# GRU node phase: reordered prefetch of hidden-gate rows, chain sums and table3 stores on the sync queue, and a deferred receiver wait on the vector engine

A Trainium2 kernel in raw Bass, reviewed for correctness before it was run.

## The reference

~~~python
import numpy as np
import jax
import jax.numpy as jnp
def _softmax(x, axis=-1):
    return jax.nn.softmax(x, axis=axis)
def _gelu(x):
    return jax.nn.gelu(x, approximate=True)
def _silu(x):
    return jax.nn.silu(x)
def _sigmoid(x):
    return jax.nn.sigmoid(x)
def _layernorm(x, axis=-1, eps=1e-05):
    m = jnp.mean(x, axis=axis, keepdims=True)
    v = jnp.var(x, axis=axis, keepdims=True)
    return (x - m) / jnp.sqrt(v + eps)
def _scatter_add(tgt, idx, src, axis=0):
    return tgt.at[idx].add(src)
def _segment_sum(src, seg, n):
    return jax.ops.segment_sum(src, seg, n)
kernel_name = 'mk_gnn_preln_d4_gnn_r32_011265'
def setup_inputs(seed: int=0):
    np.random.seed(seed)
    _w = jnp.asarray
    def _rec_inputs():
        import jax
        import jax.numpy as jnp
        _gk = jax.random.key(seed)
        x = -0.0003713 + 1 * jax.random.normal(jax.random.fold_in(_gk, 1), (3125, 256), jnp.float32)
        _s = jax.random.randint(jax.random.fold_in(_gk, 2), (25000,), 0, 3125, jnp.int32)
        _d = jax.random.randint(jax.random.fold_in(_gk, 3), (25000,), 0, 3125, jnp.int32)
        _loop = jnp.arange(3125, dtype=jnp.int32)
        src = jnp.concatenate([_s, _d, _loop])
        dst = jnp.concatenate([_d, _s, _loop])
        _o = jnp.argsort(dst, stable=True)
        src = src[_o]
        dst = dst[_o]
        edge_attr_10 = jax.random.uniform(jax.random.fold_in(_gk, 12), (53125, 10), jnp.float32, 0.0, 1)
        edge_attr_4 = 0.00109026 + 0.999989 * jax.random.normal(jax.random.fold_in(_gk, 13), (53125, 4), jnp.float32)
        edge_attr_64 = 0.000279952 + 1.00013 * jax.random.normal(jax.random.fold_in(_gk, 14), (53125, 64), jnp.float32)
        return (x, src, dst, edge_attr_10, edge_attr_4, edge_attr_64)
    x, src, dst, edge_attr_10, edge_attr_4, edge_attr_64 = _rec_inputs()
    def _L0_gnn_setup():
        import jax, jax.numpy as jnp
        import numpy as np
        N = 50000
        E = 25000
        IN, HID, OUT = (256, 512, 256)
        key = jax.random.key(seed)
        ks = jax.random.split(key, 8)
        x = jax.random.normal(ks[0], (N, IN), dtype=jnp.float32)
        edge_index = jax.random.randint(ks[1], (2, E), 0, N, dtype=jnp.int64)
        def lin(k, fan_out, fan_in):
            s = 1.0 / np.sqrt(fan_in)
            return jax.random.uniform(k, (fan_out, fan_in), jnp.float32, -s, s)
        return {'x': x, 'edge_index': edge_index, 'W1l': lin(ks[2], HID, IN), 'b1': jnp.zeros((HID,), jnp.float32), 'W1r': lin(ks[3], HID, IN), 'W2l': lin(ks[4], OUT, HID), 'b2': jnp.zeros((OUT,), jnp.float32), 'W2r': lin(ks[5], OUT, HID)}
    _L0_gnn_all = _L0_gnn_setup()
    _L0_gnn_in = {k: v for k, v in _L0_gnn_all.items() if k in ('W1l', 'b1', 'W1r', 'W2l', 'b2', 'W2r')}
    del _L0_gnn_all
    def _L1_gnn_setup():
        import jax, jax.numpy as jnp
        import numpy as np
        N, E, H, ED = (625, 10000, 256, 64)
        key = jax.random.key(seed)
        ks = jax.random.split(key, 12)
        def init_w(k, shape, fan_in):
            return (jax.random.normal(k, shape, jnp.float32) / np.sqrt(fan_in)).astype(jnp.float32)
        h = jax.random.normal(ks[0], (N, H), jnp.float32)
        edge_indices = jax.random.randint(ks[1], (2, E), 0, N, jnp.int32)
        edge_attr = jax.random.normal(ks[2], (E, ED), jnp.float32)
        din = 2 * H + ED
        W1 = init_w(ks[3], (H, din), din)
        b1 = jnp.zeros((H,), jnp.float32)
        W2 = init_w(ks[4], (H, H), H)
        b2 = jnp.zeros((H,), jnp.float32)
        W_ih = init_w(ks[5], (3 * H, H), H)
        b_ih = jnp.zeros((3 * H,), jnp.float32)
        W_hh = init_w(ks[6], (3 * H, H), H)
        b_hh = jnp.zeros((3 * H,), jnp.float32)
        return {'h': h, 'edge_indices': edge_indices, 'edge_attr': edge_attr, 'W1': W1, 'b1': b1, 'W2': W2, 'b2': b2, 'W_ih': W_ih, 'b_ih': b_ih, 'W_hh': W_hh, 'b_hh': b_hh}
    _L1_gnn_all = _L1_gnn_setup()
    _L1_gnn_in = {k: v for k, v in _L1_gnn_all.items() if k in ('W1', 'b1', 'W2', 'b2', 'W_ih', 'b_ih', 'W_hh', 'b_hh')}
    del _L1_gnn_all
    def _L2_gnn_setup():
        import jax, jax.numpy as jnp
        import numpy as np
        N = 3125
        E = 50000
        D = 256
        BN_EPS = 1e-05
        key = jax.random.key(seed)
        ks = jax.random.split(key, 6)
        node_feats = jax.random.normal(ks[0], (N, D), dtype=jnp.float32)
        src = jax.random.randint(ks[1], (E,), 0, N, dtype=jnp.int64)
        dst = jax.random.randint(ks[2], (E,), 0, N, dtype=jnp.int64)
        eps = jnp.zeros((1,), dtype=jnp.float32)
        W1 = jax.random.normal(ks[3], (D, 2 * D), dtype=jnp.float32) * (1.0 / np.sqrt(D))
        b1 = jnp.zeros((2 * D,), dtype=jnp.float32)
        W2 = jax.random.normal(ks[4], (2 * D, D), dtype=jnp.float32) * (1.0 / np.sqrt(2 * D))
        b2 = jnp.zeros((D,), dtype=jnp.float32)
        gamma = jnp.ones((D,), dtype=jnp.float32)
        beta = jnp.zeros((D,), dtype=jnp.float32)
        return {'node_feats': node_feats, 'src': src, 'dst': dst, 'eps': eps, 'W1': W1, 'b1': b1, 'W2': W2, 'b2': b2, 'gamma': gamma, 'beta': beta}
    _L2_gnn_all = _L2_gnn_setup()
    _L2_gnn_in = {k: v for k, v in _L2_gnn_all.items() if k in ('eps', 'W1', 'b1', 'W2', 'b2', 'gamma', 'beta')}
    del _L2_gnn_all
    def _L3_gnn_setup():
        import jax, jax.numpy as jnp
        import numpy as np
        MUL = 64
        N_NODES = 50000
        N_EDGES = 25000
        NUM_NEIGHBORS = 16.0
        SILU_NORM = 1.679177
        key = jax.random.key(seed)
        ks = jax.random.split(key, 9)
        node_in = jax.random.normal(ks[0], (N_NODES, 4 * MUL), dtype=jnp.float32)
        edge_src = jax.random.randint(ks[1], (N_EDGES,), 0, N_NODES)
        edge_dst = jax.random.randint(ks[2], (N_EDGES,), 0, N_NODES)
        edge_attr = jax.random.normal(ks[3], (N_EDGES, 4), dtype=jnp.float32)
        edge_len_emb = jax.random.uniform(ks[4], (N_EDGES, 10), dtype=jnp.float32)
        w_00_0 = jax.random.normal(ks[5], (MUL, MUL), dtype=jnp.float32)
        w_11_0 = jax.random.normal(ks[6], (MUL, MUL), dtype=jnp.float32)
        w_01_1 = jax.random.normal(ks[7], (MUL, MUL), dtype=jnp.float32)
        w_10_1 = jax.random.normal(ks[8], (MUL, MUL), dtype=jnp.float32)
        kf = jax.random.split(jax.random.fold_in(key, 1), 2)
        fc_w1 = jax.random.normal(kf[0], (10, 64), dtype=jnp.float32)
        fc_w2 = jax.random.normal(kf[1], (64, 1), dtype=jnp.float32)
        return {'node_in': node_in, 'edge_attr': edge_attr, 'edge_len_emb': edge_len_emb, 'w_00_0': w_00_0, 'w_11_0': w_11_0, 'w_01_1': w_01_1, 'w_10_1': w_10_1, 'fc_w1': fc_w1, 'fc_w2': fc_w2, 'edge_src': edge_src, 'edge_dst': edge_dst}
    _L3_gnn_all = _L3_gnn_setup()
    _L3_gnn_in = {k: v for k, v in _L3_gnn_all.items() if k in ('w_00_0', 'w_11_0', 'w_01_1', 'w_10_1', 'fc_w1', 'fc_w2')}
    del _L3_gnn_all
    return {'x': x, 'src': src, 'dst': dst, 'edge_attr_10': edge_attr_10, 'edge_attr_4': edge_attr_4, 'edge_attr_64': edge_attr_64, 'L0_gnn_W1l': _L0_gnn_in['W1l'], 'L0_gnn_b1': _L0_gnn_in['b1'], 'L0_gnn_W1r': _L0_gnn_in['W1r'], 'L0_gnn_W2l': _L0_gnn_in['W2l'], 'L0_gnn_b2': _L0_gnn_in['b2'], 'L0_gnn_W2r': _L0_gnn_in['W2r'], 'L1_gnn_W1': _L1_gnn_in['W1'], 'L1_gnn_b1': _L1_gnn_in['b1'], 'L1_gnn_W2': _L1_gnn_in['W2'], 'L1_gnn_b2': _L1_gnn_in['b2'], 'L1_gnn_W_ih': _L1_gnn_in['W_ih'], 'L1_gnn_b_ih': _L1_gnn_in['b_ih'], 'L1_gnn_W_hh': _L1_gnn_in['W_hh'], 'L1_gnn_b_hh': _L1_gnn_in['b_hh'], 'L2_gnn_eps': _L2_gnn_in['eps'], 'L2_gnn_W1': _L2_gnn_in['W1'], 'L2_gnn_b1': _L2_gnn_in['b1'], 'L2_gnn_W2': _L2_gnn_in['W2'], 'L2_gnn_b2': _L2_gnn_in['b2'], 'L2_gnn_gamma': _L2_gnn_in['gamma'], 'L2_gnn_beta': _L2_gnn_in['beta'], 'L3_gnn_w_00_0': _L3_gnn_in['w_00_0'], 'L3_gnn_w_11_0': _L3_gnn_in['w_11_0'], 'L3_gnn_w_01_1': _L3_gnn_in['w_01_1'], 'L3_gnn_w_10_1': _L3_gnn_in['w_10_1'], 'L3_gnn_fc_w1': _L3_gnn_in['fc_w1'], 'L3_gnn_fc_w2': _L3_gnn_in['fc_w2']}
def reference(x, src, dst, edge_attr_10, edge_attr_4, edge_attr_64, L0_gnn_W1l, L0_gnn_b1, L0_gnn_W1r, L0_gnn_W2l, L0_gnn_b2, L0_gnn_W2r, L1_gnn_W1, L1_gnn_b1, L1_gnn_W2, L1_gnn_b2, L1_gnn_W_ih, L1_gnn_b_ih, L1_gnn_W_hh, L1_gnn_b_hh, L2_gnn_eps, L2_gnn_W1, L2_gnn_b1, L2_gnn_W2, L2_gnn_b2, L2_gnn_gamma, L2_gnn_beta, L3_gnn_w_00_0, L3_gnn_w_11_0, L3_gnn_w_01_1, L3_gnn_w_10_1, L3_gnn_fc_w1, L3_gnn_fc_w2):
    import jax
    import jax.numpy as jnp
    def _L0_gnn_ref(x, edge_index, W1l, b1, W1r, W2l, b2, W2r):
        import jax, jax.numpy as jnp
        import numpy as np
        N = 50000
        E = 25000
        IN, HID, OUT = (256, 512, 256)
        src, dst = (edge_index[0], edge_index[1])
        n = x.shape[0]
        deg = jax.ops.segment_sum(jnp.ones((src.shape[0],), x.dtype), dst, num_segments=n)
        inv_deg = 1.0 / jnp.maximum(deg, 1.0)
        def sage(h, Wl, b, Wr):
            agg = jax.ops.segment_sum(h[src], dst, num_segments=n) * inv_deg[:, None]
            return agg @ Wl.T + b + h @ Wr.T
        h = jax.nn.relu(sage(x, W1l, b1, W1r))
        z = sage(h, W2l, b2, W2r)
        return z
    def _L1_gnn_ref(h, edge_indices, edge_attr, W1, b1, W2, b2, W_ih, b_ih, W_hh, b_hh):
        import jax, jax.numpy as jnp
        import numpy as np
        N, E, H, ED = (625, 10000, 256, 64)
        row, col = (edge_indices[0], edge_indices[1])
        edge_in = jnp.concatenate([h[row], h[col], edge_attr], axis=-1)
        msg = jax.nn.relu(edge_in @ W1.T + b1) @ W2.T + b2
        agg = jax.ops.segment_sum(msg, row, num_segments=h.shape[0])
        gx = agg @ W_ih.T + b_ih
        gh = h @ W_hh.T + b_hh
        xr, xz, xn = jnp.split(gx, 3, axis=-1)
        hr, hz, hn = jnp.split(gh, 3, axis=-1)
        r = jax.nn.sigmoid(xr + hr)
        z = jax.nn.sigmoid(xz + hz)
        n = jnp.tanh(xn + r * hn)
        h_new = (1.0 - z) * n + z * h
        return h_new
    def _L2_gnn_ref(node_feats, src, dst, eps, W1, b1, W2, b2, gamma, beta):
        import jax, jax.numpy as jnp
        import numpy as np
        N = 3125
        E = 50000
        D = 256
        BN_EPS = 1e-05
        n = node_feats.shape[0]
        neigh = jax.ops.segment_sum(node_feats[src], dst, num_segments=n)
        h = (1.0 + eps) * node_feats + neigh
        h = jax.nn.relu(h @ W1 + b1) @ W2 + b2
        mean = jnp.mean(h, axis=0)
        var = jnp.mean(jnp.square(h - mean), axis=0)
        h = (h - mean) * jax.lax.rsqrt(var + BN_EPS) * gamma + beta
        return h
    def _L3_gnn_ref(node_in, edge_attr, edge_len_emb, w_00_0, w_11_0, w_01_1, w_10_1, fc_w1, fc_w2, edge_src, edge_dst):
        import jax, jax.numpy as jnp
        import numpy as np
        MUL = 64
        N_NODES = 50000
        N_EDGES = 25000
        NUM_NEIGHBORS = 16.0
        SILU_NORM = 1.679177
        src = node_in[edge_src]
        s0 = src[:, :MUL]
        s1 = src[:, MUL:].reshape(-1, MUL, 3)
        a0 = edge_attr[:, 0:1]
        a1 = edge_attr[:, 1:4]
        alpha = np.float32(1.0 / np.sqrt(2.0 * MUL))
        inv_sqrt3 = np.float32(1.0 / np.sqrt(3.0))
        out0 = alpha * (jnp.einsum('ei,io->eo', s0 * a0, w_00_0) + inv_sqrt3 * jnp.einsum('eim,em,io->eo', s1, a1, w_11_0))
        out1 = alpha * (jnp.einsum('ei,io,em->eom', s0, w_01_1, a1) + jnp.einsum('eim,io->eom', s1 * a0[:, :, None], w_10_1))
        msg_ang = jnp.concatenate([out0, out1.reshape(-1, 3 * MUL)], axis=1)
        h = jax.nn.silu(edge_len_emb @ fc_w1 / np.float32(np.sqrt(10.0))) * np.float32(SILU_NORM)
        msg_rad = h @ fc_w2 / np.float32(np.sqrt(64.0))
        messages = msg_ang * msg_rad
        agg = jax.ops.segment_sum(messages, edge_dst, num_segments=node_in.shape[0])
        return agg / np.float32(np.sqrt(NUM_NEIGHBORS))
    edge_index = jnp.stack([src, dst])
    h = jnp.maximum(_layernorm(x, axis=-1), 0.0)
    x = x + _L0_gnn_ref(h, edge_index, L0_gnn_W1l, L0_gnn_b1, L0_gnn_W1r, L0_gnn_W2l, L0_gnn_b2, L0_gnn_W2r)
    h = jnp.maximum(_layernorm(x, axis=-1), 0.0)
    x = x + _L1_gnn_ref(h, edge_index, edge_attr_64, L1_gnn_W1, L1_gnn_b1, L1_gnn_W2, L1_gnn_b2, L1_gnn_W_ih, L1_gnn_b_ih, L1_gnn_W_hh, L1_gnn_b_hh)
    h = jnp.maximum(_layernorm(x, axis=-1), 0.0)
    x = x + _L2_gnn_ref(h, src, dst, L2_gnn_eps, L2_gnn_W1, L2_gnn_b1, L2_gnn_W2, L2_gnn_b2, L2_gnn_gamma, L2_gnn_beta)
    h = jnp.maximum(_layernorm(x, axis=-1), 0.0)
    x = x + _L3_gnn_ref(h, edge_attr_4, edge_attr_10, L3_gnn_w_00_0, L3_gnn_w_11_0, L3_gnn_w_01_1, L3_gnn_w_10_1, L3_gnn_fc_w1, L3_gnn_fc_w2, src, dst)
    return x
_drawn_inputs = setup_inputs
def setup_inputs(seed=0):
    import zlib
    import numpy as np
    out = dict(_drawn_inputs(seed))
    spreads = {'L0_gnn_b1': (0.0, 0.1),
     'L0_gnn_b2': (0.0, 0.1),
     'L1_gnn_b1': (0.0, 0.1),
     'L1_gnn_b2': (0.0, 0.1),
     'L1_gnn_b_ih': (0.0, 0.53),
     'L1_gnn_b_hh': (0.0, 0.693),
     'L2_gnn_b1': (0.0, 0.8),
     'L2_gnn_b2': (0.0, 0.8),
     'L2_gnn_gamma': (1.0, 0.2),
     'L2_gnn_beta': (0.0, 0.1)}
    factors = {}
    for name, (base, spread) in spreads.items():
        noise = np.random.default_rng([zlib.crc32(name.encode()), seed]).standard_normal(out[name].shape)
        drawn = base * np.exp(spread * noise) if base else spread * noise
        out[name] = jnp.asarray(drawn.astype(out[name].dtype))
    for name, factor in factors.items():
        out[name] = (out[name] * factor).astype(out[name].dtype)
    return out
~~~

## The kernel before

This version passed the check below.

Parts that the change does not touch are left out, as marked.

~~~python
from contextlib import ExitStack
import concourse.bass as bass
from concourse import mybir
F32 = mybir.dt.float32
I32 = mybir.dt.int32
ALU = mybir.AluOpType
ACT = mybir.ActivationFunctionType
AX = mybir.AxisListType
ds = bass.ds
P = 128
N_NODES = 3125
N_EDGES = 53125
D = 256
H = 512
MUL = 64
ED = 64
RAD = 10
NT = -(-N_NODES // P)
NP = NT * P
LAST = N_NODES - (NT - 1) * P
GT = 8
RING = 2 * GT
TURNS = -(-N_EDGES // (P * RING))
ET = TURNS * RING
EP = ET * P
NG = ET // GT
WIN = P
ROWS = NP + P
AW = D + 1
SLOT = 520
QAT = 260
NB = 5
NTURNS = NT // NB
TMP = RING * SLOT // NB
GRP = GT * P
EQS = 4
MATRICES = 2 * EQS
CHAINS = 4
OUTS = 8
ZEROS = 4
BNC = N_NODES // NT
EPS = 1e-5
SILU_NORM = 1.679177
ALPHA = (2.0 * MUL) ** -0.5
COEF = ALPHA * SILU_NORM / 8.0 / 4.0
PLAIN, GRU, ANG = range(3)
def gnn_program(nc, t_in, out):
    ctx = ExitStack()
    with ctx:
        def sb(name, shape, dt=F32):
            return ctx.enter_context(nc.sbuf_tensor(name, shape, dt))
        def sem(name):
            return ctx.enter_context(nc.semaphore(name))
        def dram(name, shape):
            return nc.dram_tensor(name, shape, F32, kind="Internal").ap()
# ... lines 56 to 61 left out
        table4 = dram("table4", (NP, 2 * D))
        sums_src = [dram(f"sums_src{c}", (ROWS, AW)) for c in range(CHAINS)]
        table_u = dram("table_u", (NP, H))
        table_hid = dram("table_hid", (NP, H))
# ... lines 66 to 73 left out
        zero = sb("zero", [P, AW])
        src_i = sb("src_i", [P, ET], I32)
        dst_i = sb("dst_i", [P, ET], I32)
        src_f = sb("src_f", [P, ET])
        dst_f = sb("dst_f", [P, ET])
        dup = sb("dup", [P, ET])
        sidx_src = sb("sidx_src", [P, ET], I32)
        rel = sb("rel", [P, ET])
        sidx_dst = rel[:, :].bitcast(I32)
        gather_idx = sb("gather_idx", [P, 2, GT], I32)
# ... lines 84 to 112 left out
        def h1_at(j):
            return agg[:, CHAINS * NB * AW + j * D:CHAINS * NB * AW + j * D + D]
        z = sb("z", [P, EQS, AW])
        outs = sb("outs", [P, OUTS, AW])
# ... lines 117 to 123 left out
        ea = sb("ea", [ED, 2, GT * P])
        coef_f = sb("coef_f", [P, ET * 4])
        coef = coef_f[:, :].rearrange("p (t k) -> p t k", k=4)
        radial = dup
        spare = eq_f[:, 0:ET]
        dup_col = sb("dup_col", [P, RING])
        extra = outs[:, :, :].rearrange("p a b -> p (a b)")
# ... lines 131 to 149 left out
        bank = [ctx.enter_context(nc.psum_tensor(f"bank{b}", [P, 512], F32)) for b in range(8)]
# ... lines 151 to 201 left out
        s_gout = sem("s_gout")
        s_chain_src = [sem(f"s_chain_src{c}") for c in range(CHAINS)]
        s_chain_dst = [sem(f"s_chain_dst{c}") for c in range(2)]
        s_go_src = sem("s_go_src")
# ... lines 206 to 248 left out
        def tile(q, i, v):
            return RING + ET * q + RING * i + v + 1
        def group(q, i, h):
            return 2 + NG * q + 2 * i + h + 1
# ... lines 253 to 263 left out
        NODE_TURNS = (0, NTURNS)
        EDGE_TURNS = (0, TURNS)
        HEAD_TURNS = (0, TURNS - 1)
        DST_PASSES = {0: 0, 1: 1, 3: 2, 4: 3}
        TABLES = {0: table0, 1: table1, 2: table_p, 3: table3, 4: table4}
        LOADS = 16 * 5
# ... lines 270 to 273 left out
        def chain_base(d):
            return 16 * (ZEROS * (d + 1) + (ET // 2) * d)
        block = ctx.enter_context(nc.Block())
        @block.sync
        def _(sp):
# ... lines 279 to 321 left out
            def dst_loads(p, general):
# ... lines 323 to 327 left out
                def turn(i, last=False):
                    for h in range(2):
                        if general:
                            sp.wait_ge(s_eq, ET * d + RING * i + GT * (h + 1) - RING)
                            waited(sp)
                        if p == 0:
                            sp.wait_ge(s_deq, ET * int(general) + RING * i + GT * (h + 1) - RING)
                            waited(sp)
                        if p == 3:
# ... lines 337 to 350 left out
            def dst_pass(p):
                d = DST_PASSES[p]
                sp.wait_ge(s_ready, p + 1)
                with sp.If(local == 0):
                    dst_loads(p, True)
                    for c in range(2):
                        sp.wait_ge(s_chain_dst[c], chain_base(d) + 16 * (ET // 2))
                    sp.wait_ge(s_clear, d + 1)
                    sp.dma_start(agg[:, 0:NT * AW].rearrange("p (k w) -> p k w", w=AW),
# ... lines 360 to 366 left out
            sp.dma_start(wt[:, 1024:2048], t_in["L0_w1r"]).then_inc(s_w, 16)
            sp.dma_start(wt[:, 2048:4096], t_in["L0_w2lr"]).then_inc(s_w, 16)
            sp.dma_start(wb[:, 0:256], t_in["L0_b2"].to_broadcast([P, D])).then_inc(s_w, 16)
            sp.dma_start(wb[:, 256:260], t_in["L0_b1"]).then_inc(s_ust, 16)
            dst_pass(0)
            sp.wait_ge(s_ust, 16 * (NT + 1))
            def load_u(i):
                for j in range(NB):
                    sp.wait_ge(s_hsum, freed(0, i, j))
                    sp.dma_start(tmp(j, 512, 1024), table_u[node(i, j, P), :]).then_inc(s_hin[j], 16)
            def sage_phase(i, last=False):
                for j in range(NB):
                    sp.wait_ge(s_a1, done(0, i, j))
                    sp.dma_start(table_hid[node(i, j, P), :], tmp(j, 1024, 1536)).then_inc(s_st2[j], 16)
                if not last:
                    load_u(i + 1)
                for j in range(NB):
                    sp.wait_ge(s_a2, done(0, i, j))
                    sp.dma_start(table1[node(i, j, P), :], tmp(j, 256, 512)).then_inc(s_st[j], 16)
            sp.wait_ge(s_phase, 1)
            load_u(0)
            with sp.Fori(0, NTURNS - 1) as i:
                sage_phase(i)
            sage_phase(NTURNS - 1, last=True)
            for j in range(NB):
                sp.wait_ge(s_st2[j], 16 + 16 * NTURNS)
            sp.dma_start(wt[:, 0:1024], t_in["L1_w1ab"]).then_inc(s_w, 16)
            dst_pass(1)
            sp.wait_ge(s_v[4], done(0, NTURNS - 1, NB - 1))
            sp.dma_start(wb[:, 0:256], t_in["L1_b1"].to_broadcast([P, D])).then_inc(s_w, 16)
            with sp.Fori(*NODE_TURNS) as i:
                for j in range(NB):
                    sp.wait_ge(s_h, done(1, i, j))
                    sp.dma_start(table_h1[node(i, j, P), :], tmp(j, 256, 512)).then_inc(s_st[j], 16)
                    sp.wait_ge(s_a2, done(1, i, j))
                    sp.dma_start(table_p[node(i, j, P), :], tmp(j, 512, 768)).then_inc(s_st2[j], 16)
                    sp.wait_ge(s_v[2], done(1, i, j))
                    sp.dma_start(table_q[node(i, j, P), :], tmp(j, 768, 1024)).then_inc(s_st2[j], 16)
            sp.wait_ge(s_m2, done(1, NTURNS - 1, NB - 1))
            sp.dma_start(wt[:, 0:512], t_in["L1_w2"]).then_inc(s_w, 16)
            sp.dma_start(wt[:, 512:2048], t_in["L1_wih"]).then_inc(s_w, 16)
            sp.dma_start(wt[:, 2048:3584], t_in["L1_whh"]).then_inc(s_w, 16)
            sp.dma_start(wt[0:1, 3584:3840], t_in["L1_b2"]).then_inc(s_w, 16)
            sp.dma_start(wt[0:1, 3840:4096], t_in["L1_b_ih"][:, 2 * D:3 * D]).then_inc(s_w, 16)
            sp.wait_ge(s_ready, 3)
            sp.dma_start(gates_bias[0:1, :], t_in["L1_b_ih"][:, 0:2 * D]).then_inc(s_w, 16)
            sp.dma_start(gates_bias[1:2, :], t_in["L1_b_hh"][:, 0:2 * D]).then_inc(s_w, 16)
            sp.dma_start(cand_bias, t_in["L1_b_hh"][:, 2 * D:3 * D]).then_inc(s_ghst, 16)
            for j in range(NB):
                sp.wait_ge(s_st2[j], 16 + 48 * NTURNS)
            def gru_half(i, h):
                half = slice(h * GT * P, (h + 1) * GT * P)
                sp.dma_start(rows_b[:, half], rows_row(t_in["src_row"], RING * i + GT * h)).then_inc(s_rows[h], 16)
                sp.dma_start(ea[:, h, :], t_in["edge_attr_64"][:, ds((RING * i + GT * h) * P, GT * P)]).then_inc(s_ea[h], 16)
                if gru_half.local:
                    sp.dma_start(rows_a[:, half], rows_row(t_in["dst_row"], RING * i + GT * h)).then_inc(s_rows_w[h], 16)
                    base = sp.value_load(gbase_i[0:1, ds(2 * i + h, 1)], min_val=0, max_val=N_NODES)
                    sp.dma_start(qwin[:, h, :], table_q[ds(base, P), :]).then_inc(s_qwin[h], 16)
            def gru_loads():
                for h in range(2):
                    gru_half(0, h)
                with sp.Fori(1, TURNS) as i:
                    for h in range(2):
                        sp.wait_ge(s_geq, RING * i - RING + GT * (h + 1))
                        waited(sp)
                        sp.wait_ge(s_eap, tile(0, i, GT * (h + 1) - 1 - RING))
                        if gru_half.local:
                            sp.wait_ge(s_eqt, RING * i - RING + GT * (h + 1))
                        gru_half(i, h)
                    sp.wait_ge(s_ghc, i + 1)
                    sp.dma_start(table_gh[ds(i * P - P, P), :], gh_now).then_inc(s_ghst, 16)
            with sp.If(local == 0):
                gru_half.local = False
                gru_loads()
            with sp.Else():
                gru_half.local = True
                gru_loads()
            for c in range(CHAINS):
                sp.wait_ge(s_chain_src[c], 16 * (ZEROS + ET // CHAINS))
            sp.wait_ge(s_ghst, 16 * (NT + 1))
            def load_sums(i):
                sp.wait_ge(s_tr, NB * i + NB + NT * 3)
                for c in range(CHAINS):
                    sp.dma_start(chain_sums(c).rearrange("p (k w) -> p k w", w=AW),
                                 sums_src[c][ds(i * (NB * P), NB * P), :].rearrange("(k p) w -> p k w", p=P)
                                 ).then_inc(s_sums_in, 16)
            def load_h(i):
                for j in range(NB):
                    sp.wait_ge(s_v[5], freed(0, i, j))
                    sp.dma_start(tmp(j, 512, 1024), table_gh[node(i, j, P), 0:2 * D]).then_inc(s_hin[j], 16)
                    sp.dma_start(extra[:, j * D:j * D + D], table_gh[node(i, j, P), 2 * D:3 * D]).then_inc(s_hin[j], 16)
                    sp.dma_start(h1_at(j), table_h1[node(i, j, P), :]).then_inc(s_hin[j], 16)
            def gru_phase(i, last=False):
                if not last:
                    load_sums(i + 1)
                    load_h(i + 1)
                for j in range(NB):
                    sp.wait_ge(s_h, done(2, i, j))
                    sp.dma_start(table3[node(i, j, P), :], tmp(j, 256, 512)).then_inc(s_st[j], 16)
            load_sums(0)
            sp.wait_ge(s_phase, 3)
            load_h(0)
            with sp.Fori(0, NTURNS - 1) as i:
                gru_phase(i)
            gru_phase(NTURNS - 1, last=True)
            sp.wait_ge(s_m3, done(0, NTURNS - 1, NB - 1))
            sp.dma_start(wt[:, 0:1024], t_in["L2_w1"]).then_inc(s_w, 16)
            sp.dma_start(wt[:, 1024:2048], t_in["L2_w2"]).then_inc(s_w, 16)
            sp.dma_start(wb[:, 0:4], t_in["L2_b1"]).then_inc(s_w, 16)
            sp.dma_start(wb[:, 4:6], t_in["L2_b2"]).then_inc(s_w, 16)
            sp.dma_start(wb[:, 6:8], t_in["L2_gamma"]).then_inc(s_w, 16)
            sp.dma_start(wb[:, 16:16 + D], t_in["L2_beta"].to_broadcast([P, D])).then_inc(s_w, 16)
            sp.dma_start(wb[:, 10:11], t_in["L2_eps"].to_broadcast([P, 1])).then_inc(s_w, 16)
            dst_pass(3)
            sp.wait_ge(s_phase, 4)
            with sp.Fori(*NODE_TURNS) as i:
                for j in range(NB):
                    sp.wait_ge(s_tr, freed(4, i, j))
                    sp.dma_start(tmp(j, 1280, 1536), table3[node(i, j, P), :]).then_inc(s_hin[j], 16)
            sp.wait_ge(s_a2, done(3, NTURNS - 1, NB - 1))
            sp.dma_start(wt[:, 0:1024], t_in["L3_w"]).then_inc(s_w, 16)
            with sp.Fori(*NODE_TURNS) as i:
                for j in range(NB):
                    sp.wait_ge(s_a2, done(4, i, j))
                    sp.dma_start(table4[node(i, j, P), :], tmp(j, 512, 1024)).then_inc(s_st[j], 16)
            dst_pass(4)
            out_rows = out[0:(NT - 1) * P, :].rearrange("(k p) d -> p k d", p=P)
            for c in range(NTURNS):
                sp.wait_ge(s_fin, c + 1)
                n = NB if c < NTURNS - 1 else NB - 1
                sp.dma_start(out_rows[:, c * NB:c * NB + n, :],
                             x[:, c * NB * D:(c * NB + n) * D].rearrange("p (k d) -> p k d", d=D)).then_inc(s_end, 16)
            sp.dma_start(out[(NT - 1) * P:N_NODES, :], x[0:LAST, (NT - 1) * D:NT * D]).then_inc(s_end, 16)
            sp.wait_ge(s_end, 16 * (NTURNS + 1))
        @block.gpsimd
        def _(pool):
            nc.gpsimd.iota(iota_row[:, :], [[1, 2 * P]], base=0, channel_multiplier=0,
                           allow_small_or_imprecise_dtypes=True).then_inc(s_const, 1)
            nc.gpsimd.iota(iota_p[:, :], [[0, 1]], base=0, channel_multiplier=1,
                           allow_small_or_imprecise_dtypes=True).then_inc(s_const, 1)
            nc.gpsimd.iota(dump[:, :], [[0, 1]], base=NP, channel_multiplier=1,
                           allow_small_or_imprecise_dtypes=True).then_inc(s_const, 1)
            def clear_tables(tables, signals):
                cut = [0, 7, 14, 20, NT + 1]
                for table, signal in zip(tables, signals):
                    rows = table.rearrange("(k p) w -> p k w", p=P)
                    for q in range(ZEROS):
                        n = cut[q + 1] - cut[q]
                        pool.dma_start(rows[:, cut[q]:cut[q + 1], :],
                                     zero[:, :].unsqueeze(1).to_broadcast([P, n, AW])).then_inc(signal, 16)
            pool.wait_ge(s_const_v, 1)
            def gather(p, i, v, second=False):
                k = v % RING
                h = k // GT
                if p == 2:
                    pool.wait_ge(s_zadd, tile(0, i, v - RING))
                else:
                    pool.wait_ge(s_sum, tile(DST_PASSES[p], i, v - RING))
                width = 2 * D if p == 4 else D
                waited(pool)
                pool.indirect_dma_start(slot(k, 0, width), None, TABLES[p],
                                        bass.IndirectOffsetOnAxis(ap=gather_idx[:, h, k % GT:k % GT + 1], axis=0)
                                        ).then_inc(s_g[k], 16)
                if second:
                    pool.indirect_dma_start(slot(k, QAT, QAT + D), None, table_q,
                                            bass.IndirectOffsetOnAxis(ap=gather_idx2[:, h, k % GT:k % GT + 1], axis=0)
                                            ).then_inc(s_g[k], 16)
            def scatter(p, i, v):
                if p == 2:
                    c = v % CHAINS
                    pool.wait_ge(s_gout, tile(0, i, v))
                    pool.wait_ge(s_chain_src[c], 16 * (ZEROS + RING // CHAINS * i + v // CHAINS))
                    table, signal, go = sums_src[c], s_chain_src[c], s_go_src
                else:
                    d, c, done_before = DST_PASSES[p], v % 2, GT * i + v // 2
                    pool.wait_ge(s_out, tile(d, i, v))
                    pool.wait_ge(s_chain_dst[c], chain_base(d) + 16 * done_before)
                    table, signal, go = sums_dst[c], s_chain_dst[c], s_go_dst
                pool.sem_inc(go, 1)
                pool.indirect_dma_start(table,
                                        bass.IndirectOffsetOnAxis(ap=scatter_idx[:, v // GT, v % GT:v % GT + 1], axis=0),
                                        outs[:, v % OUTS, :], None, compute_op=ALU.add).then_inc(signal, 16)
# ... lines 549 to 584 left out
            dst_pass(0)
            clear_tables(sums_src, s_chain_src)
            for j in range(NB):
                pool.wait_ge(s_st[j], stored(NTURNS * 2))
# ... lines 589 to 603 left out
        def _(act):
# ... lines 605 to 739 left out
            def out_of(i, v):
                act.wait_ge(s_gsum, tile(0, i, v))
                act.wait_ge(s_go_src, tile(0, i, v - OUTS + CHAINS))
                nc.scalar.copy(outs[:, v % OUTS, :], bank[4 + v % 2][:, 0:AW]).then_inc(s_gout, 1)
            def gru_edges(i, products=True):
# ... lines 745 to 760 left out
            gru_edges(NT, products=False)
            def gru_phase(i, first=False):
                for j in range(NB):
                    act.wait_ge(s_tr, done(3, i, j))
# ... lines 765 to 776 left out
                for j in range(NB):
                    act.wait_ge(s_v[3], done(0, i, j))
                    act.wait_ge(s_st[j], stored(3 * NTURNS + i))
                    nc.scalar.activation(tmp(j, 256, 512), extra[:, j * D:j * D + D], ACT.Tanh).then_inc(s_a3, 1)
            gru_phase(0, first=True)
            with act.Fori(1, NTURNS) as i:
                gru_phase(i)
            deviations(2, NTURNS - 1)
            normed(2, NTURNS - 1)
# ... lines 786 to 823 left out
        def _(pe):
# ... lines 825 to 849 left out
            def product(p, i, v, to, start, stop, general=False):
# ... lines 851 to 857 left out
                elif p == 4 and not general:
                    pe.wait_ge(s_eq, ET * d + GT * i + v // 2 + 1)
                else:
                    pe.wait_ge(s_eq, ET * d + RING * i + v + 1)
                w = D if p == 4 else AW
                pe.matmul(to[:, 0:w], matrix(v), slot(v, 0, w), start=start, stop=stop).then_inc(s_sum, 1)
# ... lines 864 to 1025 left out
            with pe.Fori(*NODE_TURNS) as i:
                for j in range(NB):
                    pe.wait_ge(s_sums_add, (CHAINS - 1) * (i + 1))
                    pe.wait_ge(s_v[3], freed(0, i, j))
                    for c in range(2):
# ... lines 1031 to 1102 left out
        def _(dve):
            V = nc.vector
# ... lines 1105 to 1179 left out
            def dup_count(q, i, v):
                dve.wait_ge(s_deq, ET * q + RING * i + v + 1)
                if v == 0:
                    dve.wait_ge(s_dcol, TURNS * q + i + 1)
# ... lines 1184 to 1207 left out
            with dve.If(local == 0):
                duplicates_dst()
            with dve.Else():
                V.tensor_tensor(rel[:, :].rearrange("p (g u) -> p g u", u=GT), grouped,
                                gbase[:, 0, :].unsqueeze(2).to_broadcast([P, NG, GT]), ALU.subtract).then_inc(s_sidx, 1)
            def first_indices(second):
                if second:
                    V.tensor_copy(gather_idx2[:, 0, :], dst_i[:, 0:GT])
                V.tensor_copy(gather_idx[:, 0, :], src_i[:, 0:GT]).then_inc(s_gidx, 1)
            def make_ready(p):
                if p == 2:
                    dve.sem_inc(s_ready, 1)
                    return
                first_indices(False)
                if p < 4:
                    V.memset(ring[:, :].rearrange("p (s w) -> p s w", w=SLOT)[:, :, D:D + 1], 1.0)
                dve.sem_inc(s_ready, 1)
                V.memset(agg[:, :], 0.0).then_inc(s_clear, 1)
            def indices(p, k, sidx, second, last):
                i, h = k
                if sidx is not None:
                    V.tensor_copy(scatter_idx[:, h, :], sidx[:, ds(RING * i + GT * h, GT)])
                if last:
                    dve.sem_inc(s_gidx, 1)
                    return
                if p == 2:
                    dve.wait_ge(s_zadd, tile(0, i, GT * h - 1))
                elif p < 4:
                    dve.wait_ge(s_sum, tile(DST_PASSES[p], i, GT * h - 1))
                if second:
                    V.tensor_copy(gather_idx2[:, 1 - h, :], dst_i[:, ds(RING * i + GT * h + GT, GT)])
                V.tensor_copy(gather_idx[:, 1 - h, :], src_i[:, ds(RING * i + GT * h + GT, GT)]).then_inc(s_gidx, 1)
            def half_indices(i, v):
                V.tensor_copy(gather_idx[:, v // GT, v % GT:v % GT + 4], src_i[:, ds(RING * i + v, 4)]).then_inc(s_half, 1)
            def messages(i, v):
                for m in range(3):
                    for w in range(v, v + 4):
                        if m == 0:
                            dve.wait_ge(s_weigh, RING * i + w + 1)
                        else:
                            dve.wait_ge(s_msg, 3 * (RING * i + v) + 4 * (m - 1) + w % 4 + 1)
                        waited(dve)
                        part = slot(w, D, 2 * D).rearrange("p (b o) -> p b o", o=MUL)[:, m:4:3 - m, :]
                        into = slot(w, 0, D).rearrange("p (b o) -> p b o", o=MUL)[:, 0:m + 2:m + 1, :]
                        k = 4 * (w % GT) + m + 1
                        V.scalar_tensor_tensor(into, part, coef_now[:, w // GT, k:k + 1], into,
                                               ALU.mult, ALU.add).then_inc(s_msg, 1)
            def dst_pass(p):
                d = DST_PASSES[p]
                w = D if p == 4 else AW
                dve.wait_ge(s_clear, d + 1)
                def extra_tile(i, v, general):
                    if p == 0:
                        if v % GT == 0:
                            dve.wait_ge(s_rows[v // GT], 16 * (i + 1))
                        dup_matrix(int(general), i, v, rows_b, src_f)
                        if v % GT:
                            dup_count(int(general), i, v - 1)
                        if v % GT == GT - 1:
                            dup_count(int(general), i, v)
                def extra_group(i, h, first_bank, last=False):
                    if p == 1 and h == 1 and not last:
                        dve.wait_ge(s_r2, i + 1)
                        V.tensor_tensor(x[:, ds(i * D, D)], x[:, ds(i * D, D)], bank[first_bank][:, 0:D], ALU.add
                                        ).then_inc(s_v[2], 1)
                        dve.wait_ge(s_v[2], NB + i + 1)
                        V.tensor_tensor(x[:, ds(i * D, D)], x[:, ds(i * D, D)], wb[:, 0:256], ALU.add).then_inc(s_v[4], 1)
                    if p == 3 and h == 1 and not last:
                        V.tensor_tensor(x[:, ds(i * D, D)], x[:, ds(i * D, D)], wb[:, 16:16 + D], ALU.add).then_inc(s_v[4], 1)
                    if p == 3:
                        dve.wait_ge(s_rad_o, group(0, i, h))
                        V.tensor_copy(radial[:, ds(RING * i + GT * h, GT)].rearrange("p (b u) -> p u b", b=2),
                                      bank[first_bank + 2 + h][:, 0:GT].rearrange("p (u b) -> p u b", b=2)).then_inc(s_rad, 1)
                def receivers(i, h, of):
                    if p == 4:
                        V.tensor_copy(coef_now[:, h, :], coef_f[:, ds((RING * i + GT * h) * 4, GT * 4)]).then_inc(s_coefs, 1)
                    V.tensor_copy(recv_now[:, h, :], of[:, ds(RING * i + GT * h, GT)]).then_inc(s_recv, 1)
                    dve.wait_ge(s_recv, NG * d + 2 * i + h + 1)
                    if p == 4:
                        dve.wait_ge(s_coefs, group(0, i, h))
                with dve.If(local == 0):
                    dve.wait_ge(s_sidx, 4)
                    def turn(i, last=False):
                        for h in range(2):
                            dve.wait_ge(s_go_dst, tile(d, i, GT * h - GT + 1))
                            indices(p, (i, h), sidx_dst, False, last and h == 1)
                            receivers(i, h, dst_f)
                            dve.wait_ge(s_rows_d[h], 16 * (TURNS * (d + 1) + i + 1))
                            for v in range(GT * h, GT * h + GT):
                                dve.wait_ge(s_sum, tile(d, i, v - MATRICES))
                                V.tensor_scalar(matrix(v), rows_a[:, v * P:v * P + P],
                                                recv_now[:, h, v % GT:v % GT + 1], None, ALU.is_equal).then_inc(s_eq, 1)
                                extra_tile(i, v, True)
                                if p == 4 and v % 4 == 3:
                                    messages(i, v - 3)
                            extra_group(i, h, 4, last)
                    with dve.Fori(*HEAD_TURNS) as i:
                        turn(i)
                    turn(TURNS - 1, True)
                    if p == 0:
                        dve.wait_ge(s_sum, tile(d, TURNS - 1, RING - 1))
                        dup_end(1, 4, src_f, sidx_src[:, :])
                with dve.Else():
                    dve.wait_ge(s_sidx, 1)
                    def add_window(i, h):
                        low = dve.value_load(glo_i[0:1, ds(2 * i + h, 1)], min_val=0, max_val=NT - 1)
                        dve.wait_ge(s_shifted, group(d, i, h))
                        dve.wait_ge(s_added, group(d, i, h - 1))
                        for b in range(2):
                            at = agg[:, ds((low + b) * AW, w)]
                            mm = V.tensor_tensor(at, at, bank[6 + b][:, 0:w], ALU.add)
                        mm.then_inc(s_added, 1)
                    def turn(i, first=False, last=False):
                        for h in range(2):
                            g = 2 * i + h
                            if p < 4:
                                indices(p, (i, h), None, False, last and h == 1)
                                receivers(i, h, rel)
                            V.tensor_scalar(shift[:, h, :], iota_row[:, :], goff[:, ds(g, 1)], None,
                                            ALU.is_equal).then_inc(s_shift, 1)
                            for v in range(GT * h, GT * h + GT):
                                if p < 4 or v % 2 == 0:
                                    dve.wait_ge(s_sum, tile(d, i, v - MATRICES))
                                    V.tensor_scalar(matrix(v), iota_row[:, 0:P],
                                                    recv_now[:, h, v % GT:v % GT + 1], None, ALU.is_equal).then_inc(s_eq, 1)
                                extra_tile(i, v, False)
                                if p == 4 and v % 4 == 3:
                                    messages(i, v - 3)
                                    if not last:
                                        half_indices(i + 1, v - 3)
                                if p == 4 and v % GT == 3 and not (last and h == 1):
                                    dve.wait_ge(s_eq_act, GT * i + GT // 2 * (h + 2))
                                    receivers(i + h, 1 - h, rel)
                            if not (first and h == 0):
                                add_window(i, h - 1)
                            extra_group(i, h, 0, last)
                    if p == 4:
                        half_indices(0, GT)
                        half_indices(0, GT + 4)
                        receivers(0, 0, rel)
                    turn(0, first=True)
                    with dve.Fori(1, TURNS - 1) as i:
                        turn(i)
                    turn(TURNS - 1, last=True)
                    add_window(TURNS - 1, 1)
                    if p == 0:
                        dup_end(0, 1, src_f, sidx_src[:, :])
                if p == 3:
                    dve.wait_ge(s_rad, group(0, TURNS - 1, 1))
                    V.scalar_tensor_tensor(coef[:, :, :], coef[:, :, :], COEF,
                                           radial[:, :].unsqueeze(2).to_broadcast([P, ET, 4]),
                                           ALU.mult, ALU.mult).then_inc(s_coef, 1)
                    dve.wait_ge(s_coef, 1)
                dve.wait_ge(s_sum, tile(d, TURNS - 1, RING - 1))
                with dve.If(local == 0):
                    dve.wait_ge(s_agg2_dst, 16 * (d + 1))
                with dve.Else():
                    dve.wait_ge(s_added, group(d, TURNS - 1, 1))
                dve.nop().then_inc(s_phase, 1)
            for j in range(NB):
                dve.wait_ge(s_st[j], stored(NTURNS))
            make_ready(0)
            dst_pass(0)
            dve.wait_ge(s_phase, 1)
            deg = agg[:, 0:NT * AW].rearrange("p (k w) -> p k w", w=AW)[:, :, D:AW].rearrange("p k w -> p (k w)")
            V.tensor_scalar(inv_deg[:, :], deg, 1.0, None, ALU.max).then_inc(s_wx, 1)
            dve.wait_ge(s_wx, 1)
            V.reciprocal(inv_deg[:, :], inv_deg[:, :]).then_inc(s_v[0], 1)
            dve.wait_ge(s_v[0], 1)
            dve.wait_ge(s_w, 16 * 5)
            with dve.Fori(*NODE_TURNS) as i:
                for j in range(NB):
                    dve.wait_ge(s_tr, freed(1, i, j))
                    V.tensor_scalar(tmp(j, 0, 256), agg[:, ds((NB * i + j) * AW, D)], inv_deg[:, ds(NB * i + j, 1)], None,
                                    ALU.mult).then_inc(s_v[1], 1)
                for j in range(NB):
                    dve.wait_ge(s_hin[j], 16 * (i + 1))
                    dve.wait_ge(s_m1, done(0, i, j))
                    V.tensor_tensor(tmp(j, 512, 1024), tmp(j, 512, 1024), bank[j][:, :], ALU.add).then_inc(s_hsum, 1)
            for j in range(NB):
                dve.wait_ge(s_st[j], stored(NTURNS * 2))
                dve.wait_ge(s_st2[j], 16 + 16 * NTURNS)
            make_ready(1)
            dst_pass(1)
            dve.wait_ge(s_phase, 2)
            dve.wait_ge(s_w, 16 * 7)
            def second_norm(i):
                for j in range(NB):
                    k = NB * i + j
                    V.scalar_tensor_tensor(x[:, node(i, j, D)], agg[:, ds(k * AW, D)], inv_deg[:, ds(k, 1)],
                                           x[:, node(i, j, D)], ALU.mult, ALU.add).then_inc(s_v[1], 1)
                def first(j):
                    dve.wait_ge(s_v[1], done(1, i, j))
                ln(1, i, first)
            def edge_tables(i, last=False):
                for j in range(NB):
# ... lines 1404 to 1419 left out
            def gru_pass(is_local):
# ... lines 1421 to 1429 left out
                def turn(i, last=False):
                    for h in range(2):
                        dve.wait_ge(s_go_src, tile(0, i, GT * h - GT - 1 + CHAINS))
                        indices(2, (i, h), sidx_src, not is_local, last and h == 1)
                        dve.wait_ge(s_rows[h], 16 * (TURNS + i + 1))
# ... lines 1435 to 1461 left out
            def add_chains(i):
                dve.wait_ge(s_sums_in, 16 * CHAINS * (i + 1))
                for c in range(1, CHAINS):
                    if c > 1:
                        dve.wait_ge(s_sums_add, (CHAINS - 1) * i + c - 1)
                    V.tensor_tensor(chain_sums(0), chain_sums(0), chain_sums(c), ALU.add).then_inc(s_sums_add, 1)
            def gru_phase(i, last=False):
                if not last:
                    add_chains(i + 1)
# ... lines 1471 to 1497 left out
            with dve.Fori(0, NTURNS - 1) as i:
                gru_phase(i)
            gru_phase(NTURNS - 1, last=True)
            for j in range(NB):
                dve.wait_ge(s_st[j], stored(NTURNS * 4))
# ... lines 1503 to 1576 left out
def kernel(**inputs):
# ... lines 1578 to 1603 left out
    arrays = {
        "x": padded(get("x"), NP),
        "src_cols": np.ascontiguousarray(src.reshape(ET, P).T),
        "dst_cols": np.ascontiguousarray(dst.reshape(ET, P).T),
        "src_row": src.reshape(1, EP),
        "dst_row": dst.reshape(1, EP),
        "edge_attr_4": np.ascontiguousarray(padded(get("edge_attr_4"), EP).reshape(ET, P, 4).transpose(1, 0, 2)),
        "edge_attr_10": np.ascontiguousarray(
            padded(get("edge_attr_10"), EP).reshape(NG, 2, GRP // 2, RAD).transpose(1, 3, 0, 2).reshape(2 * RAD, EP // 2)),
# ... lines 1613 to 1640 left out
    for name, a in arrays.items():
        t_in[name] = nc.dram_tensor(f"in_{name}", a.shape, mybir.dt.from_np(a.dtype), kind="ExternalInput").ap()
    out = nc.dram_tensor("out", (N_NODES, D), F32, kind="ExternalOutput").ap()
# ... lines 1644 to 1647 left out
~~~

## The change

The sync engine should fetch the first GRU gate rows as soon as the edge phase is signalled, rather than after the last scatter-adds into the chain tables. Inside the node loop, the next chain sums are requested before the previous turn's `table3` rows are stored, so the vector engine's `add_chains(i + 1)` waits less. In the destination passes, the wait on copied receivers and coefficients moves from the copy to its first use. In the windowed form of the last pass, the copy for the next half then overlaps the current half.

~~~diff
--- before.py
+++ after.py
@@ -440,10 +440,8 @@
                 gru_loads()
             with sp.Else():
                 gru_half.local = True
                 gru_loads()
-            for c in range(CHAINS):
-                sp.wait_ge(s_chain_src[c], 16 * (ZEROS + ET // CHAINS))
             sp.wait_ge(s_ghst, 16 * (NT + 1))
             def load_sums(i):
                 sp.wait_ge(s_tr, NB * i + NB + NT * 3)
                 for c in range(CHAINS):
@@ -455,21 +453,25 @@
                     sp.wait_ge(s_v[5], freed(0, i, j))
                     sp.dma_start(tmp(j, 512, 1024), table_gh[node(i, j, P), 0:2 * D]).then_inc(s_hin[j], 16)
                     sp.dma_start(extra[:, j * D:j * D + D], table_gh[node(i, j, P), 2 * D:3 * D]).then_inc(s_hin[j], 16)
                     sp.dma_start(h1_at(j), table_h1[node(i, j, P), :]).then_inc(s_hin[j], 16)
-            def gru_phase(i, last=False):
-                if not last:
-                    load_sums(i + 1)
-                    load_h(i + 1)
+            def store_h3(i):
                 for j in range(NB):
                     sp.wait_ge(s_h, done(2, i, j))
                     sp.dma_start(table3[node(i, j, P), :], tmp(j, 256, 512)).then_inc(s_st[j], 16)
-            load_sums(0)
             sp.wait_ge(s_phase, 3)
             load_h(0)
-            with sp.Fori(0, NTURNS - 1) as i:
-                gru_phase(i)
-            gru_phase(NTURNS - 1, last=True)
+            for c in range(CHAINS):
+                sp.wait_ge(s_chain_src[c], 16 * (ZEROS + ET // CHAINS))
+            load_sums(0)
+            load_sums(1)
+            load_h(1)
+            with sp.Fori(1, NTURNS - 1) as i:
+                load_sums(i + 1)
+                store_h3(i - 1)
+                load_h(i + 1)
+            store_h3(NTURNS - 2)
+            store_h3(NTURNS - 1)
             sp.wait_ge(s_m3, done(0, NTURNS - 1, NB - 1))
             sp.dma_start(wt[:, 0:1024], t_in["L2_w1"]).then_inc(s_w, 16)
             sp.dma_start(wt[:, 1024:2048], t_in["L2_w2"]).then_inc(s_w, 16)
             sp.dma_start(wb[:, 0:4], t_in["L2_b1"]).then_inc(s_w, 16)
@@ -1281,8 +1283,9 @@
                 def receivers(i, h, of):
                     if p == 4:
                         V.tensor_copy(coef_now[:, h, :], coef_f[:, ds((RING * i + GT * h) * 4, GT * 4)]).then_inc(s_coefs, 1)
                     V.tensor_copy(recv_now[:, h, :], of[:, ds(RING * i + GT * h, GT)]).then_inc(s_recv, 1)
+                def receivers_there(i, h):
                     dve.wait_ge(s_recv, NG * d + 2 * i + h + 1)
                     if p == 4:
                         dve.wait_ge(s_coefs, group(0, i, h))
                 with dve.If(local == 0):
@@ -1291,8 +1294,9 @@
                         for h in range(2):
                             dve.wait_ge(s_go_dst, tile(d, i, GT * h - GT + 1))
                             indices(p, (i, h), sidx_dst, False, last and h == 1)
                             receivers(i, h, dst_f)
+                            receivers_there(i, h)
                             dve.wait_ge(s_rows_d[h], 16 * (TURNS * (d + 1) + i + 1))
                             for v in range(GT * h, GT * h + GT):
                                 dve.wait_ge(s_sum, tile(d, i, v - MATRICES))
                                 V.tensor_scalar(matrix(v), rows_a[:, v * P:v * P + P],
@@ -1322,8 +1326,9 @@
                             g = 2 * i + h
                             if p < 4:
                                 indices(p, (i, h), None, False, last and h == 1)
                                 receivers(i, h, rel)
+                            receivers_there(i, h)
                             V.tensor_scalar(shift[:, h, :], iota_row[:, :], goff[:, ds(g, 1)], None,
                                             ALU.is_equal).then_inc(s_shift, 1)
                             for v in range(GT * h, GT * h + GT):
                                 if p < 4 or v % 2 == 0:
~~~

## The check

The check is the build for the chip, then a run in the instruction-level simulator with its race detector on. The run must end, and the outputs must be finite and agree with the reference within bounds. The ways it can end:

A. it passes
B. a data race: two accesses to the same memory (SBUF, PSUM or DRAM) that nothing orders, a PSUM bank conflict among them
C. a semaphore race: a wait that different increments can meet, or an increment or clear that is not ordered with a wait and can change what the wait sees
D. deadlock or hang: instructions wait on each other for ever, whether the build finds the cycle, the simulator stops, or the run times out
E. NaN or inf turns up in an output or on the way
F. wrong values: finite, but they differ from the reference by more than the check allows
G. a read of memory that was never written or still holds another tile's data, or an access out of bounds
H. the build refuses the kernel: no space, an operand or instruction that the hardware rules do not allow, or a check of the builder such as low-precision accumulation
I. the chip stops the program with an error

## The review, before the run

**Receiver split, DVE.** For `p < 4`, and in the general branch, `receivers` is followed at once by `receivers_there`, so nothing changes.

For local `p == 4`, the copies are (0,0) plus one per half except the last: 1 + 51 = 52 = NG. The wait `NG * d + 2 * i + h + 1` therefore names a copy already issued earlier on the same in-order engine. `matrix(v)` and `messages` of a half read `recv_now[:, h]` and `coef_now[:, h]` only after the wait at the top of that half. The rest of the current half touches slot h, while the prefetch writes slot 1-h. Safe.

**Order of the SP loop.** The new sequence is h0, sums0, sums1, h1, then for i = 1..3: sums(i+1), store(i-1), h(i+1). It ends with store 3 and store 4. That gives five loads of each kind and five stores, so the totals on `s_sums_in`, `s_hin` and `s_st` are unchanged.

**Deadlock in the loop.** The only swap is sums(i+1) ahead of store(i-1).
- Reading `done` with an initial offset of NB, as `NB + i + 1` on `s_v[2]` suggests, sums(i+1) waits for all transposes of turn i.
- Those need `s_sums_add` of turn i and `s_v[3]` of turn i-1.
- The store of turn i-1 is needed by the Tanh of turn i (`stored(3 * NTURNS + i)`), which comes later.
- Store(i-2) is already issued by then. No cycle is visible.

**Chain buffers.** `load_sums(1)` overwrites `chain_sums` only after turn 0's transposes (`s_tr`). The DRAM reads of `sums_src` still follow the `s_chain_src` waits. Safe.

**First `load_h(0)`: the least trusted place.** It now runs after `s_ghst` and `s_phase` 3 but before the `s_chain_src` waits. Its destinations are `tmp(j, 512, 1024)`, `h1_at(j)` and `extra[:, j * D:j * D + D]`.

`extra` is not separate storage: `extra = outs[:, :, :].rearrange("p a b -> p (a b)")`. `outs` is the source of the scatter-add: `outs[:, v % OUTS, :], None, compute_op=ALU.add).then_inc(signal, 16)`, with `signal = s_chain_src[c]`.

In numbers, five j's write columns 0 to 1279 of `extra`. Slots are 257 wide, so this covers slots 0 to 3 whole and 252 columns of slot 4. In the last edge turn, v = 8..12 occupy exactly slots 0..4. Each chain is serial, so these are among the last three scatters of every chain.

The full count `16 * (ZEROS + ET // CHAINS)` = 16 * 108 shows that those reads have ended. The Trainium skill, in "DMA: Bandwidth & Descriptors", says that nothing orders DMAs across the engines except a wait on the completion semaphore. The old order had that wait before any `load_h`; the new one has it after.

What remains is whether `s_phase` 3 covers it. That increment lies in lines left out. In the shown text, only `scatter` and the sync queue wait on `s_chain_src`. The DVE gru turn waits on `s_go_src`, which counts scatters started, and only to `GT * h - GT - 1 + CHAINS`, tile 3 of the last turn. Even a wait for the last `go` would prove only tiles up to 11 finished, and tile 12 sits in slot 4. `s_v[5]` at `freed(0, 0, j)` is met by its initial credit. `s_ghst` concerns `gh_now` and `cand_bias` only.

Unless the hidden code waits for the chains, the load writes `outs` while gpsimd's DMAs still read it.

**Secondary doubt.** If `s_phase` 3 is raised after `add_chains(0)`, waiting for it before `load_sums(0)` would hang. The old order would have tolerated that.

**Other checks.** Shapes, dtypes and bounds are unchanged. `i - 1` starts at 0 and `i + 1` ends at 4. There is no new arithmetic.

Chances: A 14%, B 73%, C 2%, D 7%, E 1%, F 1%, G 1%, H 1%, I 0%.

Forecast: B

## The result

The version failed with a data race.

~~~text
RaceCondition: Single-core race (core 0)
WRITE(outs) without proper synchronization with prior op READ(outs) that updates s_chain_src0 to 1712, but this WRITE only waited on s_chain_src0 >= 1696. Both are SDMA packets (numbered per (queue, engine) ring, over the whole run, in the order their producers registered them): prior is packets on SWDGE queue 0 (qPoolDynamic) engines 0,1,2,3,4,5,6,7,8,9,10,11,12,13,14,15 (#1672 on engine 0); current is packets on HWDGE queue of SP (qSPDynamicHW) engines 0,1,2,3,4,5,6,7,8,9,10,11,12,13,14,15 (#542 on engine 0): different DMA queues, and nothing but a waited semaphore orders packets across queu [cut]
Prior Instruction I-3805 :  PL DMACopy out=[dt.float32@sums_src0_set:[[257, 3328], [1, 257]]] in=[dt.float32@outs_set:[[2056, 128], [1, 257]], dt.int32@scatter_idx_set+8:[[16, 128], [1, 1]], R[Pool_last_index_3803]] queue=qPoolDynamic mode=Copy oob_is_err=True cce_op=AluOpType.add single_packet=False ant_dge_precooked=False  update:S[s_chain_src0]+=16
Current Instruction I-858 :  SP DMACopy out=[dt.float32@outs_set:[[2056, 128], [1, 256]]] in=[dt.float32@table_gh_set+512:[[768, 128], [1, 256]]] queue=qSPDynamicHW mode=Copy oob_is_err=True cce_op=AluOpType.bypass single_packet=False ant_dge_precooked=True  update:S[s_hin0]+=16
~~~

## The repair

A later version passed the same check. Against the failing version:

~~~diff
--- before.py
+++ after.py
@@ -453,22 +453,22 @@
                     sp.wait_ge(s_v[5], freed(0, i, j))
                     sp.dma_start(tmp(j, 512, 1024), table_gh[node(i, j, P), 0:2 * D]).then_inc(s_hin[j], 16)
                     sp.dma_start(extra[:, j * D:j * D + D], table_gh[node(i, j, P), 2 * D:3 * D]).then_inc(s_hin[j], 16)
                     sp.dma_start(h1_at(j), table_h1[node(i, j, P), :]).then_inc(s_hin[j], 16)
             def store_h3(i):
                 for j in range(NB):
                     sp.wait_ge(s_h, done(2, i, j))
                     sp.dma_start(table3[node(i, j, P), :], tmp(j, 256, 512)).then_inc(s_st[j], 16)
             sp.wait_ge(s_phase, 3)
-            load_h(0)
             for c in range(CHAINS):
                 sp.wait_ge(s_chain_src[c], 16 * (ZEROS + ET // CHAINS))
             load_sums(0)
+            load_h(0)
             load_sums(1)
             load_h(1)
             with sp.Fori(1, NTURNS - 1) as i:
                 load_sums(i + 1)
                 store_h3(i - 1)
                 load_h(i + 1)
             store_h3(NTURNS - 2)
             store_h3(NTURNS - 1)
             sp.wait_ge(s_m3, done(0, NTURNS - 1, NB - 1))
~~~

## Which parts matter

Each of these was run through the same check:

- only the part of the repair at lines 462 to 462 (from `load_h(0)`) of the failing version: deadlocked ("DeadlockException: Deadlock detected! / simulate(): machine quiescent with 45 timeline(s) still parked — deadlock: /   core 0 I-17910: parked on SemWait { wait: SyncWait { sync_type: semaphore, id: 226, ant_name: Some("s_hin0"), wait_mode: sem_ge_reg, wait_value: None, wait_reg: Some("DVE_tmp_14459") }, receive_overhead_ns: 11 }")
- only the part of the repair at lines 466 to 466 (from `load_sums(1)`) of the failing version: failed with a data race, as before

## Why

**The fault.** `load_h(0)` was moved ahead of the `s_chain_src` waits. Its middle DMA writes `extra[:, j * D:j * D + D]`. `extra` is a view of `outs`, from `extra = outs[:, :, :].rearrange("p a b -> p (a b)")`. `outs` is also what the scatter-adds of the edge phase read: `outs[:, v % OUTS, :], None, compute_op=ALU.add).then_inc(signal, 16)`.

**The numbers.** TURNS is 26, so ET is 416 and each chain carries 416 / 4 = 104 scatters after 4 clearing DMAs. The full count is 16 * 108 = 1728.

The message names the read that takes `s_chain_src0` to 1712. 1712 / 16 = 107, less 4 clears, is the 103rd scatter of chain 0, with 102 before it. `RING // CHAINS * i + v // CHAINS` gives 102 = 4 * 25 + 2, so i = 25 (the last turn) and v = 8. The printed operands agree. `scatter_idx_set+8` is the first column of the second half, and `outs_set` at offset 0 is slot 8 % 8 = 0.

The write is `outs_set:[[2056, 128], [1, 256]]` from `table_gh_set+512`, updating `s_hin0`. That is row 0, column 2 * D, with j = 0: the first `extra` load of `load_h(0)`.

**Why 1696.** Gpsimd waits for `s_chain_src0` at 16 * (4 + 102) = 1696 before it issues tile 8, then raises `s_go_src`. It waits for 1712 only before tile 12.

ScalarE's `out_of` waits on `tile(0, i, v - OUTS + CHAINS)`. For v = 15 that is the start of tile 11, assuming `s_go_src` begins with a credit of RING (lines left out). An order through that wait carries 1696 and no more. This matches the message, though the path from it to the sync queue through `s_ghst` or `s_phase` is not printed.

The reuse rule of `outs` thus shows that tiles up to 7 of the last turn are finished. The load overwrites columns 0 to 1279, the slots of tiles 8 to 12. Only tile 8 is reported. Tiles 9 to 12 follow from the same arithmetic.

**The repair.** `load_h(0)` moves below the wait for 1728 on every chain, and below `load_sums(0)`. Every scatter's read has then completed before the write is issued. This cures the race, because the wait is on the completion count of the very DMAs that read `outs`.

The runs of parts show that the two lines form one move.
- Adding the later call alone leaves the early write in place and fails with a data race, as before.
- Removing the early call alone deadlocks. In code order the sync queue then runs `load_sums(0)`, `load_sums(1)` and `load_h(1)`, so its next increment of `s_hin0` is in `load_h(1)`. That call stands behind `sp.wait_ge(s_v[5], freed(0, i, j))`. The vector engine's GRU phase presumably waits for that phase's first load (the wait is in lines left out), and that load no longer exists. The parked wait is on `s_hin0`, and its register is named `DVE_tmp_14459`. So the vector engine most likely waits for a load that the sync queue no longer issues in time. Which turn it is in, and which wait holds the sync queue, is not printed.

**Not involved.** The repair leaves untouched the `receivers_there` split, the loop order that puts `load_sums(i + 1)` before `store_h3(i - 1)`, and the `s_phase` wait ahead of the chain waits. The repaired version passes with all three. Putting `load_h(0)` between the chain waits and `load_sums(0)` should also remove the race (not run).

## On a chip

Yes, if a scatter is still in flight when the load lands: the DMA page of the Trainium skill says that only a waited completion semaphore orders DMAs. The scatter-add could then add `table_gh` values into `sums_src0`, giving wrong sums without an error. No chip run is shown, so how often this happens is open.

## The review in hindsight

The review forecast B and named the place. Two steps decided it. It read `extra` as a view of `outs` and turned columns 0 to 1279 into slots 0 to 4. It then asked which wait proves that the last scatters had ended: "The full count `16 * (ZEROS + ET // CHAINS)` = 16 * 108 shows that those reads have ended."

Two points could be tighter. It cited the vector engine's wait on `s_go_src` up to tile 3, but not the stronger one in ScalarE's `out_of`, up to tile 11. With the credit assumed above, that shown line yields 1696 exactly, and it would have strengthened the case that ordering stops short of tile 8. Also, "among the last three scatters of every chain" is loose: tiles 8 to 11 are the second-to-last of the four chains, and tile 12 is the last of chain 0.

The secondary doubt, a hang from waiting for `s_phase` 3 before `load_sums(0)`, is closed by the repaired version, which keeps that order and passes.

## What to carry to other kernels

When a load is moved ahead of a wait, list every buffer it writes under all its alias names, and ask which of their earlier readers and writers that wait was covering. A semaphore raised when a DMA is issued does not prove that this DMA has completed. With serial chains as here it proves that the earlier DMAs of its chain have ended, but not the last ones in flight; in this kernel a wait on their full completion count covers those.
